# A change to a kernel

A Trainium2 kernel in Tile. Each change is traced through the code before it is run; then its result is given, and at the end why.

## The inputs

The reference program's inputs, by name, type and shape:

~~~text
x: float32 [4096, 256]
adj: float32 [4096, 4096]
L0_gnn_W: float32 [256, 256]
L0_gnn_b: float32 [256]
L0_gnn_a: float32 [8, 64]
L1_gnn_weight: float32 [256, 256]
L1_gnn_bias: float32 [256]
L2_gnn_W1: float32 [64, 256]
L2_gnn_W2: float32 [64, 64]
L2_gnn_W3: float32 [64, 256]
L2_gnn_U1: float32 [2, 256, 256]
L2_gnn_U2: float32 [2, 256, 256]
L2_gnn_ln_g: float32 [256]
L2_gnn_ln_b: float32 [256]
L3_gnn_W: float32 [512, 256]
L3_gnn_b: float32 [256]
~~~

## The kernel

This version passes the check below. Parts that the changes do not touch are left out, as marked.

~~~python
import math
from contextlib import ExitStack
import concourse.bass as bass
import concourse.tile as tile
from concourse import mybir
from concourse._compat import with_exitstack
from concourse.masks import make_identity
F32 = mybir.dt.float32
I32 = mybir.dt.int32
F32R = mybir.dt.float32r
BF16 = mybir.dt.bfloat16
FP8 = mybir.dt.float8e4
U8 = mybir.dt.uint8
# ... lines 14 to 18 left out
PSUM = bass.MemoryType.PSUM
DRAM = bass.MemoryType.DRAM
P = 128
# ... lines 22 to 36 left out
class Net:
    def __init__(self, ctx, tc, args, out):
        self.ctx, self.tc, self.nc, self.out = ctx, tc, tc.nc, out
        self.__dict__.update(args)
        self.N, self.D = self.x.shape
        self.NB = self.N // P
        assert self.D == 256 and self.N % 1024 == 0 and self.N <= 4096
        self.rows = lambda a: a.rearrange("(b p) d -> p b d", p=P)
    def constants(self):
        nc = self.nc
        pool = self.ctx.enter_context(self.tc.tile_pool(name="const", bufs=1))
        self.ident = pool.tile([P, P], F32, name="ident")
# ... lines 49 to 72 left out
    def transposed(self, psum, pool, src, name, bufs=2, out=None):
# ... lines 74 to 77 left out
        for c in range(2):
            ps = psum.tile([P, 512], F32, name="ps_tp")
# ... lines 80 to 92 left out
    def split(self, dst, src):
        self.nc.scalar.copy(dst[:, 0, :], src)
        self.nc.vector.tensor_sub(dst[:, 1, :], src, dst[:, 0, :].bitcast(F32))
    def open_x(self):
        pool = self.ctx.enter_context(self.tc.tile_pool(name="x", bufs=1, side="right"))
        self.X = pool.tile([P, self.NB, self.D], F32, name="X")
    def open_split(self):
        pool = self.ctx.enter_context(self.tc.tile_pool(name="split", bufs=1))
        self.XD = pool.tile([P, self.NB, 2, self.D], F32R, name="XD")
    def out_space(self):
        pool = self.ctx.enter_context(self.tc.tile_pool(name="xos", bufs=1, space=DRAM))
        self.xo = pool.tile([self.NB, P, 2, self.D], F32, name="xo")
        self.xd = pool.tile([self.NB, P, 2, self.D], F32, name="xd")
    def adj_space(self):
        N, NB = self.N, self.NB
        pool = self.ctx.enter_context(self.tc.tile_pool(name="adjs", bufs=1, space=DRAM))
        self.IT = min(1024, N)
        self.nad = pool.tile([N // self.IT, P, NB, self.IT], U8, name="nad")
        self.adjs = pool.tile([self.NB, P, self.NB, P], F32, name="adjs")
    def keep(self, pool, a, b, g, G=8):
        nc = self.nc
        to = self.adjs[b, :, g * G:(g + 1) * G, :]
        k = b - g * G
        if not 0 <= k < G:
            nc.sync.dma_start(to, a.bitcast(F32))
            return
        own = pool.tile([P, P], F32R, name="adj_own")
        nc.gpsimd.tensor_add(own, a[:, k, :].bitcast(F32), self.ident)
        nc.sync.dma_start(to[:, k, :], own.bitcast(F32))
        for part in (slice(0, k), slice(k + 1, G)):
            if part.start < part.stop:
                nc.sync.dma_start(to[:, part, :], a[:, part, :].bitcast(F32))
    def adj_product(self, pool, ps, b, rhs, bufs=3, G=4):
        nc = self.nc
        for g in range(self.NB // G):
            a = pool.tile([P, G, P], F32R, name="adj_piece", bufs=bufs)
            nc.sync.dma_start(a.bitcast(F32), self.adjs[bass.ds(b, 1), :, g * G:(g + 1) * G, :].rearrange("o p g i -> (o p) g i"))
            for k in range(G):
                jc = g * G + k
                nc.tensor.matmul(ps, a[:, k, :], rhs(jc).rearrange("p s d -> p (s d)"),
                                 start=(jc == 0), stop=(jc == self.NB - 1))
            yield
    def bytes_of(self, pool, b, G=8):
        nas = []
        for g in range(self.NB // G):
            na = pool.tile([P, G, self.IT], U8, name="na", bufs=2 * (self.NB // G))
# ... lines 139 to 149 stand in the diff
            edges = nas[g][:, :, at:at + P].bitcast(FP8)
            if g % 2:
                nc.scalar.mul(a, edges, 2.0 ** 5)
            else:
                nc.vector.tensor_scalar_mul(a, edges, 2.0 ** 5)
            pieces.append(a)
        return pieces
    def layer0(self):
        nc, tc, NB, D, N = self.nc, self.tc, self.NB, self.D, self.N
        H, C = 8, 32
        C1 = C + 1
        IT = min(1024, N)
        Q = IT // P
        keep = self.ctx.enter_context(tc.tile_pool(name="l0k", bufs=1, space=DRAM))
        self.fits = keep.tile([1, 1], I32, name="fits")
        with ExitStack() as ctx:
            pool = ctx.enter_context(tc.tile_pool(name="l0", bufs=1))
            dram = ctx.enter_context(tc.tile_pool(name="l0d", bufs=1, space=DRAM))
            both = pool.tile([P, NB, 2, H], F32, name="both")
            lp, lc = both[:, :, 0, :], both[:, :, 1, :]
            nlc = pool.tile([P, NB, H], F32, name="nlc")
            fac = pool.tile([P, 4, NB, H], F32, name="fac")
            lpd = dram.tile([H, N], F32, name="lpd")
            def row_logits(t, h, it):
                nc.gpsimd.dma_start(t, bass.AP(tensor=lpd.tensor, offset=lpd.offset + h * N + it * IT, ap=[[0, P], [1, IT]]))
                return t
            first = pool.tile([P, IT], F32, name="lpb0")
            nad = self.nad
# ... lines 178 to 180 left out
            self.sums0(both, nlc, fac, lpd, nad, zd, gmd, lambda: row_logits(first, 0, 0))
            self.open_x()
            self.load1()
            X, xr = self.X, self.rows(self.x)
            gp = ctx.enter_context(tc.tile_pool(name="l0gm", bufs=1))
            work = ctx.enter_context(tc.tile_pool(name="l0w", bufs=2))
            psum = ctx.enter_context(tc.tile_pool(name="l0ps", bufs=2, space=PSUM))
            K = 4
            gm = gp.tile([P, NB, H // 2, 6 * C1], BF16, name="gm")
            na = gp.tile([P, NB, IT], U8, name="na")
            later = []
            per_head = Q // 2 // (H // 2)
            for half in range(2):
                for it in range(N // IT):
                    i0 = it * Q
                    for g in range(NB // K):
                        nc.sync.dma_start(na[:, g * K:(g + 1) * K], nad[it, :, g * K:(g + 1) * K, :])
                        if it == 0:
                            nc.sync.dma_start(gm[:, g * K:(g + 1) * K], gmd[half, :, g * K:(g + 1) * K])
                    if half:
                        nc.sync.dma_start(X[:, i0:i0 + Q, :], xr[:, i0:i0 + Q, :])
# ... lines 202 to 263 left out
        with self.tc.If(self.nc.values_load(self.fits, min_val=0, max_val=1) == 0):
            self.general0()
    def factors0(self, wp, ps, both, nlc, fac):
        nc, NB = self.nc, self.NB
# ... lines 268 to 273 left out
        pt = ps.tile([P, 512], F32, name="ps_tp")
# ... lines 275 to 281 left out
        pb = ps.tile([P, 512], F32, name="ps_tp")
        nc.tensor.matmul(pb[:, :3 * H], one, diag, start=True, stop=True)
        big = wp.tile([P, 3, H], F32, name="big")
# ... lines 285 to 303 left out
    def sums0(self, both, nlc, fac, lpd, nad, zd, gmd, then):
        nc, tc, NB, D, N = self.nc, self.tc, self.NB, self.D, self.N
# ... lines 306 to 308 left out
        IT = min(1024, N)
        with ExitStack() as ctx:
            wp = ctx.enter_context(tc.tile_pool(name="l0a", bufs=1))
            work = ctx.enter_context(tc.tile_pool(name="l0aw", bufs=2))
            pre = ctx.enter_context(ExitStack())
            ps = pre.enter_context(tc.tile_pool(name="l0aps", bufs=1, space=PSUM))
# ... lines 315 to 338 left out
            for b in range(0, NB, 2):
# ... lines 340 to 360 left out
                pl = ps.tile([P, 512], F32, name="ps_tp")
# ... lines 362 to 406 left out
            G = 4
            for b in range(0, NB, 2):
                it, i = divmod(b * P, IT)
# ... lines 410 to 441 left out
    def general0(self):
        nc, tc, NB, D, X = self.nc, self.tc, self.NB, self.D, self.X
        H, C = 8, 32
        C1 = C + 1
        IT = 512
        Q = IT // P
        G = min(8, NB)
        with ExitStack() as ctx:
# ... lines 450 to 458 left out
            with ExitStack() as pre:
                wp = pre.enter_context(tc.tile_pool(name="l0pre", bufs=1))
                ps = pre.enter_context(tc.tile_pool(name="l0ps", bufs=2, space=PSUM))
# ... lines 462 to 488 left out
            ep = ctx.enter_context(tc.tile_pool(name="l0e", bufs=2))
# ... lines 490 to 493 left out
            with tc.For_i(0, NB, Q) as i0:
# ... lines 495 to 545 left out
                def attend(h, bc, e0):
                    po = ps_o.tile([C1, IT], F32, name="po")
                    for g in range(NB // 2):
                        e1 = ep.tile([P, 2, IT], F32, name="e1", bufs=3)
                        e2 = ep.tile([P, 2, IT], F32, name="e2", bufs=2)
# ... lines 551 to 576 left out
                ahead = largest(0)
                for h in range(H):
                    now, ahead = ahead, (largest(h + 1) if h + 1 < H else None)
                    attend(h, *now)
                xs = X[:, bass.ds(i0, Q), :]
# ... lines 582 to 584 left out
    def load1(self):
        self.ctx1 = ExitStack()
        pool = self.pool1 = self.ctx1.enter_context(self.tc.tile_pool(name="l1", bufs=1, side="right"))
        self.weight1, self.bias1 = self.load_w(pool, self.w1, "w1"), self.load_row(pool, self.b1, "bias1")
    def layer1(self):
        nc, tc, NB, D, X = self.nc, self.tc, self.NB, self.D, self.X
        with self.ctx1 as ctx:
            pool, w1, bias, dg = self.pool1, self.weight1, self.bias1, self.diagr
            work = ctx.enter_context(tc.tile_pool(name="l1w", bufs=2))
            psum = ctx.enter_context(tc.tile_pool(name="l1ps", bufs=2, space=PSUM))
            XD = self.XD
            for g in range(NB // 4):
                xT = self.transposed(psum, work, X[:, 4 * g:4 * g + 4, :], "xT")
                for q in range(4):
                    ps = psum.tile([P, 512], F32, name="ps_sup")
                    for c in range(2):
                        nc.tensor.matmul(ps[:, :D], xT[:, c, q * P:(q + 1) * P], w1[:, c, :],
                                         start=(c == 0), stop=(c == 1))
                    self.split(XD[:, 4 * g + q], ps[:, :D])
            pd = psum.tile([P, 512], F32, name="ps_sup")
            for jc in range(NB):
                nc.tensor.matmul(pd, dg[:, jc:jc + 1].to_broadcast([P, P]), XD[:, jc].rearrange("p s d -> p (s d)"),
                                 start=(jc == 0), stop=(jc == NB - 1))
            row = pool.tile([P, D], F32, name="row1")
            nc.vector.tensor_add(row, pd[:, :D], bias)
            nc.vector.tensor_add(row, row, pd[:, D:])
            nas = []
            ahead = self.adj_pieces(work, nas, 0)
            for b in range(NB):
                ps = psum.tile([P, 512], F32, name="ps_adj")
                now, ahead = ahead, None
                for g, a in enumerate(now):
                    self.keep(work, a, b, g)
                    for k in range(8):
                        jc = g * 8 + k
                        nc.tensor.matmul(ps, a[:, k, :], XD[:, jc].rearrange("p s d -> p (s d)"),
                                         start=(jc == 0), stop=(jc == NB - 1))
                if b + 1 < NB:
                    ahead = self.adj_pieces(work, nas, b + 1)
                xb = X[:, b:b + 1, :]
                nc.vector.tensor_add(xb[:, 0], xb[:, 0], ps[:, :D])
                nc.vector.tensor_add(xb[:, 0], xb[:, 0], ps[:, D:])
                nc.vector.tensor_add(xb[:, 0], xb[:, 0], row)
                self.layernorm(work, xb, xb)
                nc.gpsimd.dma_start(self.xd[b, :, 0, :], xb[:, 0])
    def layer2(self):
        nc, tc, NB, D, X, N = self.nc, self.tc, self.NB, self.D, self.X, self.N
# ... lines 632 to 646 stand in the diff
            w1 = pre[:A, 320:576].rearrange("p (c m) -> p c m", c=2)
            for t, w in ((aw1, self.aw1t), (aw3, self.aw3t)):
                nc.scalar.dma_start(t, w.rearrange("(c p) m -> p c m", p=P))
            nc.scalar.dma_start(aw2, self.aw2t)
            for c in range(2):
                pt = psum.tile([P, 512], F32, name="ps_tp")
                nc.tensor.transpose(pt[:A, :P], aw1[:, c, :], self.ident)
                nc.scalar.copy(w1[:, c, :], pt[:A, :P])
            for c in range(2):
                pt = psum.tile([P, 512], F32, name="ps_tp")
# ... lines 657 to 661 left out
            nc.vector.tensor_scalar_add(rdeg, self.deg, 1.0)
            nc.vector.reciprocal(rdeg, rdeg)
            start = pool.tile([P, 2], I32, name="start")
            nc.vector.memset(start[:, 0:1], LEAST_BITS)
# ... lines 666 to 672 stand in the diff
                nc.vector.memset(cs[:, i:i + 1], v)
            spread = pool.tile([P, NB], F32, name="spread")
            hvar = pool.tile([P, NB], F32, name="hvar")
            rsp = pool.tile([P, NB], F32, name="rsp")
# ... lines 677 to 679 left out
            above = pool.tile([P, NB], F32, name="above")
# ... lines 681 to 683 left out
            M = N // 256
            T = N // 512
            tin = pool.tile([P, NB, T], BF16, name="tin")
            tto = pool.tile([P, NB, T], BF16, name="tto")
            qd = dram.tile([P, 2, N], F32, name="qd")
# ... lines 689 to 692 left out
            xtd = dram.tile([NB, P, 2, D], F32, name="xtd")
            rowd = dram.tile([1, NB + 1], I32, name="rowd")
            XD = self.XD
            def at(b):
                return bass.ds(b, 1)
            def held(step, b, n):
                src = X if step else es[1].rearrange("p (b d) -> p b d", d=D)
                b = b if step else b % 16
                return src[:, b:b + n, :].rearrange("p q (c m) -> p q c m", c=2)
            def keys(step, src):
                ws, _, qs = es
# ... lines 704 to 708 left out
                sums = kept[A:A + 1, 400:528].rearrange("p (s m) -> p s m", s=2)
                qps = [t[A:, c:c + 1024].rearrange("p (s m) -> p s m", s=2) for t, c in ((kept, 1024), (ws, 3072))]
                for s in range(2):
                    nc.vector.tensor_copy(id2[:, s, :], self.ident[:A, :A])
                nc.vector.tensor_copy(mom1[:, :A], self.ident[:A, :A])
                nc.vector.memset(kr[:, :, A:A + 1], 1.0)
                for g in range(NB // 4):
                    yield
                    xT = held(step, 4 * g, 4)
                    pl = psum.tile([P, 2, 512], F32, name="ps_logit", bufs=2)
                    for c in range(2):
                        for q in range(4):
                            nc.tensor.transpose(pl[:, c, q * P:(q + 1) * P], src[:, 4 * g + q, c * P:(c + 1) * P], self.ident)
                    nc.scalar.copy(xT.rearrange("p q c m -> p c q m"), pl.rearrange("p c (q m) -> p c q m", q=4))
                    cols = slice(g * 512, (g + 1) * 512)
                    pk = psum.tile([P, 512], F32, name="ps_tp")
# ... lines 725 to 728 left out
                    nc.scalar.copy(qs[A:, cols], pk[A:, :])
                    qp = qps[g % 2]
                    nc.scalar.copy(qp[:, 0].bitcast(F32R), pk[A:, :])
                    nc.vector.tensor_sub(qp[:, 1].bitcast(F32R), qs[A:, cols], qp[:, 0])
                    pr = psum.tile([P, 512], F32, name="ps_tp")
                    for q in range(4):
                        nc.tensor.transpose(pr[:, q * A:(q + 1) * A], qs[:A, g * 512 + q * P:g * 512 + (q + 1) * P],
                                            self.ident[:A, :A])
# ... lines 737 to 740 left out
                pm = ps1.tile([P, 512], F32, name="ps_r")
                for b in range(NB):
                    nc.tensor.matmul(pm[:A + 1, :A + 1], kr[:, b, :], kr[:, b, :], start=(b == 0), stop=(b == NB - 1))
                nc.vector.tensor_scalar_mul(mom1[:, A:], pm[:A, :A + 1], 1.0 / N)
                nc.vector.tensor_copy(sums[:, 0], pm[A:A + 1, :A])
                nc.vector.tensor_scalar_mul(sums[:, 1], sums[:, 0], -1.0 / N / N)
                pc = psum.tile([P, 512], F32, name="ps_tp")
                nc.tensor.matmul(pc[:, :2 * A + 1], id2.rearrange("p s m -> p (s m)"), mom1, start=True, stop=True)
                nc.vector.tensor_copy(mom, pc[:, :2 * A + 1])
                for c in range(N // 1024):
# ... lines 751 to 753 left out
                    nc.scalar.copy(kT[:A, cols], kc)
                    nc.vector.tensor_sub(kT[A:, cols], kc, kT[:A, cols].bitcast(F32))
                pc = psum.tile([P, 512], F32, name="ps_tp")
                nc.tensor.matmul(pc[:A, :A], sums[:, 0], sums[:, 1], start=True, stop=True)
                nc.vector.tensor_add(mom1[:, A:2 * A], mom1[:, A:2 * A], pc[:A, :A])
                pc = psum.tile([P, 512], F32, name="ps_tp")
# ... lines 760 to 762 left out
            def spreads(step, mom, qs, qg):
                for g in range(NB // 4):
                    pg = psum.tile([P, 512], F32, name="ps_tp")
# ... lines 766 to 771 left out
                    nc.scalar.copy(t, pg[:, :, :A])
                    nc.vector.tensor_mul(t, t, pg[:, :, A:])
                    nc.vector.tensor_reduce(hvar[:, 4 * g:4 * g + 4], t, AX.X, ALU.add)
                nc.vector.tensor_scalar_max(hvar, hvar, 1e-6)
                nc.scalar.activation(lnr, hvar, AF.Ln)
                nc.scalar.activation(spread, lnr, AF.Exp, scale=0.5)
                nc.scalar.activation(rsp, lnr, AF.Exp, scale=-0.5)
                nc.scalar.activation(lnr, lnr, AF.Identity, scale=0.5, bias=cs[:, 0:1])
                if step == 0:
                    nc.vector.tensor_scalar(hvar, hvar, 0.5, -0.7, op0=ALU.mult, op1=ALU.add)
                    nc.vector.tensor_scalar_add(qsp, spread, QUANTILE[-1])
                else:
# ... lines 784 to 790 stand in the diff
                    for s in range(2):
# ... lines 792 to 802 stand in the diff
            def fma(out, x, scale, bias, func=AF.Identity):
                nc.scalar.activation(out, x, func, scale=scale, bias=bias)
                return out
            def evaluate(name, e, c, bufs=1):
                S = small(name, bufs=bufs)
                junk = work.tile([P, N], BF16, name="v", bufs=1)
                nc.vector.scalar_tensor_tensor(junk, e, c, e, op0=ALU.is_ge, op1=ALU.mult, accum_out=S)
                return S
            def queries(b):
                q = work.tile([P, 2, P], F32R, name="q", bufs=2)
                nc.sync.dma_start(q.bitcast(F32), qd[:, :, b * P:(b + 1) * P])
# ... lines 814 to 820 stand in the diff
                above = ABOVE[step]
                e = es[b % 3][:, :N]
                Z = Zs[:, b:b + 1]
                t = small("t")
                z = small("z")
                if step == 0:
                    nc.scalar.activation(t, Z, AF.Ln, scale=(1 - TOP_P) / N)
# ... lines 828 to 832 left out
                else:
                    nc.scalar.activation(t, Z, AF.Ln, scale=1 / N)
# ... lines 835 to 838 left out
                nc.scalar.activation(c1, z, AF.Exp, scale=spread[:, b:b + 1])
                nc1 = small("nc1")
                nc.scalar.mul(nc1, c1, -1.0)
                yield
# ... lines 843 to 849 left out
                def rest(k):
                    if k == 0:
                        nc.scalar.activation(z, z, AF.Square)
                        fma(ri, z, 0.5, lnr[:, b:b + 1], AF.Exp)
# ... lines 854 to 865 left out
                if b < 2:
                    for k in range(4):
                        rest(k)
                    junk = work.tile([P, N], BF16, name="v", bufs=1)
                    nc.vector.scalar_tensor_tensor(junk, e, c1, e, op0=ALU.is_ge, op1=ALU.mult, accum_out=S1)
                else:
                    fs = small("fs", 4)
                    for s in range(2):
                        for i, f in ((0, AF.Relu), (2, AF.Sign)):
                            ja = work.tile([P, HALF], U8, name="ja", bufs=1)
                            nc.scalar.activation(ja, e[:, s * HALF:(s + 1) * HALF], f, bias=nc1,
                                                 accum_out=fs[:, i + s:i + s + 1])
# ... lines 878 to 904 left out
            def nucleus(step, b, c, low, far, thr, pm=None, gw=None, sq=None):
                e = es[b % 3][:, :N]
                Z = Zs[:, b:b + 1]
# ... lines 908 to 921 left out
                for s in range(2):
                    v = work.tile([P, HALF], F32, name="v", bufs=1)
                    ec = e[:, s * HALF:(s + 1) * HALF]
                    nc.vector.scalar_tensor_tensor(v, ec, hi, ec, op0=ALU.is_lt, op1=ALU.mult,
                                                   accum_out=sb[:, s:s + 1])
# ... lines 927 to 929 left out
                    yield
                c8 = cand.rearrange("p (j k) -> p j k", k=8)
                nc.vector.tensor_reduce(hids[:, b:b + 1], c8[:, :, 7], AX.X, ALU.max)
# ... lines 933 to 940 left out
                yield
# ... lines 942 to 949 left out
                nc.vector.tensor_reduce(cut, tmp, AX.X, ALU.max)
                kept = small("kept", TOPS, 1)
                nc.vector.tensor_scalar(kept, bef[:, :TOPS], thr, None, op0=ALU.is_lt)
                nc.vector.scalar_tensor_tensor(tmp, top, cut, kept, op0=ALU.is_equal, op1=ALU.mult, accum_out=K)
                r = small("inv", bufs=3)
                nc.vector.tensor_mul(tmp, kept, bef[:, 1:])
                nc.vector.tensor_reduce(r, tmp, AX.X, ALU.max)
# ... lines 957 to 961 left out
                nc.vector.tensor_reduce(nxt, tmp, AX.X, ALU.min)
                nc.vector.tensor_tensor(nxt, nxt, hi, ALU.min)
                nc.vector.tensor_scalar(rest, cand, cut, None, op0=ALU.is_equal)
                with nc.allow_low_precision(reason="counts up to 16"):
                    nc.vector.tensor_reduce(tin[:, b, :], rest.rearrange("p (j k) -> p j k", k=16), AX.X, ALU.add)
# ... lines 967 to 971 left out
                yield
                for j in range(T):
                    ec = e[:, j * 512:(j + 1) * 512]
                    nc.vector.scalar_tensor_tensor(ec, ec, edge[:, j:j + 1], ec, op0=ALU.is_ge, op1=ALU.mult)
                return r
            def reload(src, a, b):
# ... lines 978 to 984 stand in the diff
                            e2, Z = exact_scores(b)
                            r2 = exact_nucleus(e2, Z)
                            if step == 1:
                                finish(b, whole(closing(b, attention(e2), r2, bases(b))))
                            else:
                                store(b, attention(e2), r2)
                    with tc.If(nc.values_load(row[:, NB - 1:NB], min_val=0, max_val=1) == 0):
                        if step == 1:
                            e2, Z = exact_scores(NB - 1)
                            r2 = exact_nucleus(e2, Z)
                            nc.scalar.mul(h[:, 0], attention(e2)[:, :D], r2)
                        else:
# ... lines 997 to 1003 stand in the diff
                nc.vector.tensor_scalar(tmp, Zs, 1e30, None, op0=ALU.is_lt)
                nc.vector.scalar_tensor_tensor(ok, Zs, 1e-20, tmp, op0=ALU.is_gt, op1=ALU.mult)
                nc.vector.scalar_tensor_tensor(ok, cuts, 0.0, ok, op0=ALU.is_gt, op1=ALU.mult)
# ... lines 1007 to 1012 left out
                nc.vector.tensor_sub(tin, tto, tin)
                flat = lambda t: t.rearrange("p b m -> p (b m)")
                nc.vector.tensor_scalar(flat(tto), flat(tto), 0.0, None, op0=ALU.is_gt)
# ... lines 1016 to 1021 stand in the diff
                nc.vector.tensor_reduce(each, pt[:NB, :P], AX.X, ALU.min)
                pt = psum.tile([P, 512], F32, name="ps_tp")
                nc.tensor.transpose(pt[:1, :NB], each, self.ident[:NB, :NB])
                row = work.tile([1, NB + 1], I32, name="row", bufs=1)
                nc.vector.tensor_copy(row[:, :NB], pt[:1, :NB])
                nc.vector.tensor_reduce(row[:, NB:], pt[:1, :NB], AX.X, ALU.min)
                nc.sync.dma_start(rowd, row)
                return rowd
            def exact_scores(b, e=None):
                q = work.tile([P, 2, P], F32R, name="q", bufs=2)
# ... lines 1032 to 1038 stand in the diff
                Z = work.tile([P, 1], F32, name="Z", bufs=1)
                nc.scalar.activation(e, e, AF.Exp, bias=nb, accum_out=Z)
                return e, Z
            def exact_nucleus(e, Z):
                CH = 1024
                thr = work.tile([P, 1], F32, name="thr", bufs=1)
                nc.vector.tensor_scalar_mul(thr, Z, TOP_P)
                junk = work.tile([P, N], BF16, name="v", bufs=1)
                t, cand = start[:, 0:1], start[:, 1:2]
                for bit in range(FREE_BITS - 1, -1, -1):
                    S = work.tile([P, 1], F32, name="S", bufs=1)
                    nc.vector.scalar_tensor_tensor(junk, e, cand.bitcast(F32), e, op0=ALU.is_ge, op1=ALU.mult,
                                                   accum_out=S)
# ... lines 1052 to 1060 left out
                S = work.tile([P, 1], F32, name="S", bufs=1)
                nc.vector.scalar_tensor_tensor(junk, e, tf, e, op0=ALU.is_gt, op1=ALU.mult, accum_out=S)
# ... lines 1063 to 1067 left out
                sums = work.tile([P, N // CH], F32, name="sums", bufs=1)
                before = -1.0
                for c in range(N // CH):
# ... lines 1071 to 1080 left out
                    nc.vector.scalar_tensor_tensor(ec, eq, lim[:, 1:2], ec, op0=ALU.mult, op1=ALU.add,
                                                   accum_out=sums[:, c:c + 1])
                r = work.tile([P, 1], F32, name="r", bufs=1)
                nc.vector.tensor_reduce(r, sums, AX.X, ALU.add)
# ... lines 1085 to 1087 left out
            def turn(e, g):
                pt = psum.tile([P, 512], F32, name="ps_tp")
                for k in range(4):
                    jc = 4 * g + k
                    nc.tensor.transpose(pt[:, k * P:(k + 1) * P], e[:, jc * P:(jc + 1) * P], self.ident)
# ... lines 1093 to 1101 left out
                pa = ps1.tile([P, 512], F32, name="ps_a")
# ... lines 1103 to 1106 left out
                pr = ps1.tile([P, 512], F32, name="ps_r")
# ... lines 1108 to 1147 left out
            def result(steps):
                try:
                    next(steps)
                except StopIteration as end:
                    return end.value
            def whole(steps):
                while True:
                    try:
                        next(steps)
                    except StopIteration as end:
                        return end.value
# ... lines 1159 to 1169 left out
            def bank():
                return psum.tile([P, 512], F32, name="ps_tp")
            def project(step, b):
                two = slice(b, b + 2)
                rows = lambda t: t.rearrange("b p d -> p b d")
                pl = psum.tile([P, 2, 512], F32, name="ps_logit", bufs=2)
# ... lines 1176 to 1186 left out
                for q in range(2):
                    for c in range(2):
                        nc.tensor.matmul(pl[:, q, :], xT[:, q, c, :], wt[:, c].rearrange("p k m -> p (k m)"),
                                         start=(c == 0), stop=(c == 1))
                xb = work.tile([P, 2, D], F32, name="xb", bufs=2)
                if step == 0:
                    nc.scalar.copy(XD[:, two, 0, :], pl[:, :, :D])
                    nc.scalar.copy(xb, pl[:, :, D:])
                    nc.vector.tensor_sub(XD[:, two, 1, :], pl[:, :, :D], XD[:, two, 0, :].bitcast(F32))
                    nc.scalar.dma_start(rows(pd[two]), xb)
                    xs = work.tile([P, 2, D], F32, name="part", bufs=1)
                    nc.gpsimd.tensor_add(xs, X[:, two, :], affine.unsqueeze(1).to_broadcast([P, 2, D]))
                    nc.gpsimd.dma_start(rows(xd[two, :, 1, :]), xs)
                else:
                    nc.sync.dma_start(xb, rows(xd[two, :, 0, :]))
                    nc.scalar.copy(X[:, two, :], pl[:, :, :D])
                    xs = work.tile([P, 2, D], F32, name="part", bufs=1)
                    nc.scalar.copy(xs, pl[:, :, D:])
# ... lines 1205 to 1210 left out
            def closing(b, pa, r, xb, hand=None, queue=nc.scalar):
# ... lines 1212 to 1214 left out
                if hand:
                    hand(h)
                    yield
                nc.gpsimd.tensor_add(hb, hb, xb[:, 0])
                yield
# ... lines 1220 to 1222 left out
                yield
                self.layernorm(work, h, h, nc.gpsimd)
                yield
                queue.dma_start(xo[at(b), :, 0].rearrange("o p d -> (o p) d"), hb)
                return h
            def ahead3(b, h, pz, last=False, queue=nc.scalar):
                part = XD[:, b] if last else work.tile([P, 2, D], F32, name="part", bufs=1).bitcast(F32R)
                nc.scalar.copy(part[:, 0], pz[:, D:])
                nc.scalar.copy(h[:, 0], pz[:, :D])
                nc.vector.tensor_sub(part[:, 1], pz[:, D:], part[:, 0].bitcast(F32))
                yield
                if not last:
                    queue.dma_start(xtd[at(b)].rearrange("o p s d -> (o p) s d"), part.bitcast(F32))
                queue.dma_start(xo[at(b), :, 1].rearrange("o p d -> (o p) d"), h[:, 0])
            def finish(b, h, last=False):
                whole(ahead3(b, h, weighted(turned(h[:, 0], bank()), bank()), last))
            def weights(step):
                ut = (self.u1t, self.u2t)[step]
# ... lines 1241 to 1246 stand in the diff
                if step == 0:
                    found = keys(0, X)
                found = whole(found)
                whole(scores(0, queries(0)))
# ... lines 1251 to 1253 left out
                for b in range(0, NB, 2):
                    if b == 16:
                        whole(scores(1, queries(1)))
                        guess = drained(guessed(step, 1))
                    if edge:
                        v = result(edge)
# ... lines 1260 to 1268 left out
                pr = whole(diffusion(step, 0))
                whole(diffused(step, 0, pr, xb))
                whole(keep(step, 0, xb))
                pr = whole(diffusion(step, 1))
                aTs = [turn(es[0], g) for g in range(2)]
                q, xb = queries(2), base(step, 1)
                xc, pa, done, guessing = None, None, {}, iter(())
                pieces = (0, 0, 2, 1, 2, 1, 2, 0) if step == 0 else (0, 0, 2, 1, 1, 2, 1, 1)
                with tc.manual_schedule(engines={ET.PE, ET.Activation, ET.DVE, ET.Pool}):
                    for b in range(NB - 1):
                        ahead = b + 2 < NB
                        edge = nucleus(step, b + 1, *guess)
                        if ahead:
# ... lines 1282 to 1287 stand in the diff
                                    if step == 0:
                                        store(b - 1, pa, rs.pop(b - 1))
                                    else:
                                        close = closing(b - 1, pa, rs.pop(b - 1), xc, queue=nc.gpsimd)
                                        next(close)
                                difs = diffused(step, b + 1, pr, xb)
                                next(difs)
                                kept = keep(step, b + 1, xb)
                                pa = ps1.tile([P, 512], F32, name="ps_a")
                                if not ahead:
                                    whole(guessing)
                                    guessing = iter(())
                            if s < 2 and ahead:
                                next(score)
                                if s == 0:
                                    whole(guessing)
                                    guessing = guessed(step, b + 2)
                                next(score)
                                if s == 1:
                                    next(score, None)
                            if step == 1 and b - 2 in done:
                                if s == 2:
                                    pl = psum.tile([P, 2, 512], F32, name="ps_logit", bufs=2)
# ... lines 1311 to 1317 stand in the diff
                            if s == 3 and step == 1 and b - 2 in done:
                                put = ahead3(b - 2, done.pop(b - 2), pz, queue=nc.gpsimd)
                                next(put)
                            if s in (1, 3, 7) and close:
                                v = result(close)
                                if s == 7:
                                    done[b - 1] = v
                            if s in (2, 4, 6):
                                result(kept)
                            if s == 6 and put:
                                whole(put)
                            if s == 2 and ahead and b + 3 < NB:
                                q = queries(b + 3)
                            if s == 6:
                                if ahead:
# ... lines 1333 to 1335 left out
                            if s >= 2 and ahead:
                                guess = next(guessing)
                            if s < 6:
                                v = result(edge)
                                if v is not None:
                                    rs[b + 1] = v
                            if s == 0:
# ... lines 1343 to 1352 stand in the diff
                                reload((xfd, xtd)[step], 0, NB - 4)
                b = NB - 1
                r = rs.pop(b)
                flag = nc.values_load(row[:, NB:], min_val=0, max_val=1)
                if step == 0:
                    store(b - 1, pa, rs.pop(b - 1))
                    mend(step, row, flag, es[b % 3][:, :N], r)
                else:
                    close = closing(b - 1, pa, rs.pop(b - 1), xc)
                    next(close)
                    finish(b - 2, done.pop(b - 2))
                pa = ps1.tile([P, 512], F32, name="ps_a")
                aTs = [turn(es[b % 3], 0)]
                if step == 0:
                    found = keys(1, X)
                    next(found)
                for g in range(8):
                    if g < 7:
                        aTs.append(turn(es[b % 3], g + 1))
                    gather(pa, aTs.pop(0), g)
                    if step == 0:
                        to = min(4 * g + 4, NB - 1)
                        nc.sync.dma_start(X[:, 4 * g:to, :], xad[4 * g:to].rearrange("b p d -> p b d"))
                        if g > 1:
                            next(found)
                    elif g == 4:
                        finish(b - 1, whole(close))
                if step == 0:
                    nc.scalar.mul(X[:, b, :], pa[:, :D], r)
                    reload(xfd, NB - 4, NB)
                else:
# ... lines 1384 to 1417 stand in the diff
                nc.scalar.mul(low, ps[:, D:], rdeg[:, b:b + 1])
                nc.vector.tensor_add(x[:, 1], x[:, 1], bias)
                h = work.tile([P, 1, D], F32, name="h")
                nc.vector.tensor_add(x[:, 1], x[:, 1], low)
                nc.vector.scalar_tensor_tensor(h[:, 0], ps[:, :D], rdeg[:, b:b + 1], x[:, 1], op0=ALU.mult, op1=ALU.add)
                nc.vector.scalar_tensor_tensor(h[:, 0], h[:, 0], 0.0, x[:, 0], op0=ALU.max, op1=ALU.add)
# ... lines 1424 to 1440 stand in the diff
    net.constants()
    net.adj_space()
    net.out_space()
# ... lines 1444 to 1449 left out
def kernel(**inputs):
    import numpy as np
    import concourse.bacc as bacc
    from concourse.bass_utils import run_bass_kernel_spmd
# ... lines 1454 to 1485 left out
~~~

## The check

Each version is built for the chip and then run in the instruction-level simulator with its race detector on. The run must end, and the outputs must be finite and agree with the reference within bounds. A version can fail by a data race, a semaphore race, a deadlock, NaN or inf, wrong values, a read of memory that it has not written, or a refusal by the build. The simulator fills memory that was never written with NaN and refuses most reads of bytes that still belong to an earlier tile. Tile gives a tile its slot at its first write; tiles of one tag take their slots in the order in which the code first writes them, while other ready work may be reordered; a deadlock over slots is found when the kernel is built. The race detector takes semaphore waits and drains, with what follows from them, as order. Queue order serves between TensorE's matmuls and transposes, except in the row-tile case below; on another engine it does not order a compute instruction's write after an earlier compute instruction's read, whatever the distance. It also counts as data races, when nothing orders them, two engines on one PSUM bank and 32-partition quadrant, reads included; two matmuls from different row tiles of one tiling mode into one bank and quadrant; and two Pool instructions in which different Q7 cores both read or both write the same 16 partitions, the cores being counted from each operand's start partition. A wait on an engine's compute instruction covers its earlier compute instructions. Most reads of SBUF or PSUM bytes last written under another tensor's name are refused, padding included.

## Change 1, to the kernel above

~~~diff
--- before.py
+++ after.py
@@ -139,11 +139,11 @@
             self.nc.scalar.dma_start(na, self.nad[b * P // self.IT, :, g * G:(g + 1) * G, :])
             nas.append(na)
         return nas
-    def adj_pieces(self, pool, nas, b, G=8):
+    def adj_pieces(self, pool, nas, b, G=8, load=None):
         nc = self.nc
         at = b * P % self.IT
         if at == 0:
-            nas[:] = self.bytes_of(pool, b)
+            nas[:] = (load or self.bytes_of)(pool, b)
         pieces = []
         for g in range(self.NB // G):
             a = pool.tile([P, G, P], F32R, name="adj_piece", bufs=2 * (self.NB // G))
@@ -632,15 +632,18 @@
         A = 64
         HALF = N // 2
         with ExitStack() as ctx:
-            pool = ctx.enter_context(tc.tile_pool(name="l2", bufs=1))
-            work = ctx.enter_context(tc.tile_pool(name="l2w", bufs=2))
-            psum = ctx.enter_context(tc.tile_pool(name="l2ps", bufs=2, space=PSUM))
-            ps1 = ctx.enter_context(tc.tile_pool(name="l2ps1", bufs=1, space=PSUM))
+            big = ExitStack()
+            rows2 = big.enter_context(tc.tile_pool(name="l2", bufs=1))
+            pool = ctx.enter_context(tc.tile_pool(name="l2s", bufs=1, side="right"))
+            work = ctx.enter_context(tc.tile_pool(name="l2w", bufs=2, side="right"))
+            self.ctx3 = ExitStack()
+            psum = self.psum2 = self.ctx3.enter_context(tc.tile_pool(name="l2ps", bufs=2, space=PSUM))
+            ps1 = self.ps2 = self.ctx3.enter_context(tc.tile_pool(name="l2ps1", bufs=1, space=PSUM))
             dram = ctx.enter_context(tc.tile_pool(name="l2d", bufs=1, space=DRAM))
             xo = self.xo
             wt = pool.tile([P, 2, 2, D], F32, name="wt")
             wkq = pool.tile([P, 2, 2, A], F32, name="wkq")
-            es = [pool.tile([P, 4096], F32, name=f"e{i}") for i in range(3)]
+            es = [rows2.tile([P, 4096], F32, name=f"e{i}") for i in range(3)]
             pre = es[0]
             aw1, aw3 = (pre[:, i * 128:(i + 1) * 128].rearrange("p (c m) -> p c m", c=2) for i in range(2))
             aw2 = pre[:A, 256:256 + A]
@@ -666,7 +669,7 @@
             nc.vector.memset(start[:, 1:2], LEAST_BITS | 1 << (FREE_BITS - 1))
             ones = pool.tile([P, 1], F32, name="ones")
             nc.vector.memset(ones, 1.0)
-            kT = pool.tile([P, N], F32R, name="kT")
+            kT = rows2.tile([P, N], F32R, name="kT")
             consts = [math.log(math.sqrt(2 * math.pi) / N), *QUANTILE, -FEW, 0.5 * N, 14.0, 0.75, 0.5, 400.0, CENTRAL[1], -400.0]
             cs = pool.tile([P, len(consts)], F32, name="cs")
             for i, v in enumerate(consts):
@@ -784,7 +787,7 @@
                     nc.vector.tensor_scalar_mul(hvar, hvar, -0.5)
                     nc.vector.tensor_mul(hvar, hvar, rsp)
                     nc.vector.tensor_scalar(qsp, spread, CENTRAL[2], CENTRAL[3], op0=ALU.mult, op1=ALU.add)
-            def product(q, out, **exp):
+            def product(q, out, sums):
                 e2 = out.rearrange("p (c n) -> p c n", n=1024)
                 for c in range(HALF // 512):
                     pl = psum.tile([P, 2, 512], F32, name="ps_logit", bufs=2)
@@ -792,11 +795,7 @@
                         for t in range(2):
                             nc.tensor.matmul(pl[:, s, :], q[:, t, :], kT[:, (2 * c + s) * 512:(2 * c + s + 1) * 512],
                                              start=(t == 0), stop=(t == 1))
-                    to = e2[:, c]
-                    if exp:
-                        nc.scalar.activation(to, pl.rearrange("p s n -> p (s n)"), AF.Exp, accum_out=exp["sums"][:, c:c + 1])
-                    else:
-                        nc.scalar.copy(to, pl.rearrange("p s n -> p (s n)"))
+                    nc.scalar.activation(e2[:, c], pl.rearrange("p s n -> p (s n)"), AF.Exp, accum_out=sums[:, c:c + 1])
                     yield
             def small(name, n=1, bufs=1):
                 return work.tile([P, n], F32, name=name, bufs=bufs)
@@ -814,7 +813,7 @@
                 return q
             def scores(b, q):
                 zp = small("zp", HALF // 512, bufs=2)
-                yield from product(q, es[b % 3][:, :N], sums=zp)
+                yield from product(q, es[b % 3][:, :N], zp)
                 zj = small("zj", HALF // 512)
                 nc.scalar.activation(zj, zp, AF.Identity, accum_out=Zs[:, b:b + 1])
             def guessed(step, b):
@@ -978,7 +977,7 @@
                 for k in range(a, b, 4):
                     to = min(k + 4, b)
                     nc.sync.dma_start(XD[:, k:to].bitcast(F32), src[k:to].rearrange("b p s d -> p b s d"))
-            def mend(step, row, flag, e, r, h=None):
+            def mend(step, row, flag, e, r, h=None, pairs=None):
                 with tc.If(flag == 0):
                     with tc.For_i(0, NB - 1, 1) as b:
                         with tc.If(nc.values_load(row[:, at(b)], min_val=0, max_val=1) == 0):
@@ -997,7 +996,8 @@
                             e2, Z = exact_scores(NB - 1, e)
                             nc.vector.tensor_copy(r, exact_nucleus(e2, Z))
                     if step == 1:
-                        reload(xtd, 0, NB - 1)
+                        reload(xtd, 0, NB - 4)
+                        whole(both(pairs))
             def settled():
                 ok = work.tile([P, NB], F32, name="okay", bufs=1)
                 tmp = work.tile([P, NB], F32, name="okt", bufs=1)
@@ -1016,6 +1016,7 @@
                 nc.vector.scalar_tensor_tensor(flat(tto), flat(tin), 0.0, flat(tto), op0=ALU.is_lt, op1=ALU.mult)
                 nc.vector.tensor_reduce(tmp, tto, AX.X, ALU.max)
                 nc.vector.scalar_tensor_tensor(ok, tmp, 0.0, ok, op0=ALU.is_equal, op1=ALU.mult)
+                yield
                 pt = psum.tile([P, 512], F32, name="ps_tp")
                 nc.tensor.transpose(pt[:NB, :P], ok, self.ident)
                 each = work.tile([NB, 1], F32, name="each", bufs=1)
@@ -1032,7 +1033,11 @@
                 nc.sync.dma_start(q.bitcast(F32), qd[:, :, bass.ds(b * P, P)])
                 if e is None:
                     e = es[(NB - 2) % 3][:, :N]
-                whole(product(q, e))
+                for c in range(N // 512):
+                    pl = bank()
+                    for t in range(2):
+                        nc.tensor.matmul(pl, q[:, t, :], kT[:, c * 512:(c + 1) * 512], start=(t == 0), stop=(t == 1))
+                    nc.scalar.copy(e[:, c * 512:(c + 1) * 512], pl)
                 nb = work.tile([P, 1], F32, name="nb", bufs=1)
                 nc.vector.tensor_reduce(nb, e, AX.X, ALU.max)
                 nc.vector.tensor_scalar(nb, nb, -1.0, LOG_LIFT, op0=ALU.mult, op1=ALU.add)
@@ -1241,6 +1246,23 @@
                 for i in range(2):
                     nc.scalar.dma_start(wt[:, :, i], ut[1 - i].rearrange("(c p) m -> p c m", p=P))
                 nc.scalar.dma_start(affine, row_broadcast((self.ln_b, self.ln_g)[step], D))
+            def early(ps, b, groups):
+                for g in groups:
+                    a = work.tile([P, 4, P], F32R, name="adj_piece", bufs=3)
+                    nc.sync.dma_start(a.bitcast(F32), self.adjs[b, :, 4 * g:4 * g + 4, :])
+                    k = b - 4 * g
+                    if 0 <= k < 4:
+                        nc.gpsimd.tensor_sub(a[:, k, :], a[:, k, :].bitcast(F32), self.ident)
+                    for k in range(4):
+                        jc = 4 * g + k
+                        if jc == NB - 1:
+                            yield a
+                        nc.tensor.matmul(ps, a[:, k, :], XD[:, jc].rearrange("p s d -> p (s d)"),
+                                         start=(jc == 0), stop=(jc == NB - 1))
+                    yield
+            def both(pairs):
+                for b in range(2):
+                    yield from early(pairs[:, b], b, range(7))
             weights(0)
             for step in range(2):
                 nc.scalar.preload_act_table_set("natural_log_exp_and_others")
@@ -1282,6 +1304,10 @@
                             score = scores(b + 2, q)
                             beside = diffusion(step, b + 2)
                         close, kept, put = None, None, None
+                        if step == 1 and not ahead:
+                            pairs = psum.tile([P, 2, 512], F32, name="ps_logit", bufs=2)
+                            beside = both(pairs)
+                            pieces = (0, 2, 2, 2, 2, 2, 2, 2)
                         for s in range(8):
                             if s == 0:
                                 if b:
@@ -1311,7 +1337,7 @@
                                     xT = turned(done[b - 2][:, 0], pl[:, 0])
                                 elif s == 3:
                                     pz = weighted(xT, pl[:, 1])
-                            if ahead:
+                            if ahead or step == 1:
                                 for _ in range(pieces[s]):
                                     next(beside)
                             gather(pa, aTs.pop(0), s)
@@ -1343,10 +1369,13 @@
                                 whole(difs)
                             if s == 4 and not ahead:
                                 row = settled()
+                                next(row)
                             if s < 6:
                                 aTs.append(turn(es[b % 3], s + 2))
                             elif ahead:
                                 aTs.append(turn(es[(b + 1) % 3], s - 6))
+                        if not ahead:
+                            row = result(row)
                         if ahead:
                             pr = result(beside)
                             if b + 3 == NB:
@@ -1384,34 +1413,62 @@
                     hand = []
                     close = closing(b, pa, r, bases(b), hand.append)
                     next(close)
-                    mend(step, row, flag, None, None, *hand)
+                    mend(step, row, flag, None, None, *hand, pairs)
+                    big.close()
+                    self.begin3()
+                    third = ps1.tile([P, 512], F32, name="ps_r")
+                    beside = early(third, 2, range(8))
+                    for g in range(7):
+                        next(beside)
                     reload(xtd, NB - 4, NB - 1)
+                    rests = [early(pairs[:, k], k, (7,)) for k in range(2)] + [beside]
+                    for t in rests:
+                        next(t)
                     finish(b, whole(close), True)
+                    for t in rests:
+                        next(t)
+                    self.early3 = pairs[:, 0], pairs[:, 1], third
+    def begin3(self):
+        nc, NB = self.nc, self.NB
+        work = self.work3 = self.ctx3.enter_context(self.tc.tile_pool(name="l3w", bufs=2))
+        def load(pool, b, G=8):
+            it = b * P // self.IT
+            nas = []
+            for g in range(NB // G):
+                if it % 2:
+                    na = pool.tile([P, G, self.IT], U8, name="na", bufs=NB // G)
+                else:
+                    na = self.X[:, g * G:(g + 1) * G, :].rearrange("p b d -> p (b d)").bitcast(U8)
+                    na = na.rearrange("p (k i) -> p k i", k=G)
+                nc.scalar.dma_start(na, self.nad[it, :, g * G:(g + 1) * G, :])
+                nas.append(na)
+            return nas
+        nas = load(work, 0)
+        self.pieces3 = lambda b: self.adj_pieces(work, nas, b, load=load)
+        self.ahead3 = {b: self.pieces3(b) for b in (3, 4)}
     def layer3(self):
         nc, tc, NB, D = self.nc, self.tc, self.NB, self.D
         G = 8
-        with ExitStack() as ctx:
-            pool = ctx.enter_context(tc.tile_pool(name="l3", bufs=1))
-            work = ctx.enter_context(tc.tile_pool(name="l3w", bufs=2))
-            psum = ctx.enter_context(tc.tile_pool(name="l3ps", bufs=4, space=PSUM))
+        with self.ctx3 as ctx:
+            pool = ctx.enter_context(tc.tile_pool(name="l3", bufs=1, side="right"))
+            work = ctx.enter_context(tc.tile_pool(name="l3s", bufs=2, side="right"))
             bias = self.load_row(pool, self.b3, "bias3")
             rdeg = pool.tile([P, NB], F32, name="rdeg3")
             nc.vector.tensor_scalar_max(rdeg, self.deg, 1.0)
             nc.vector.reciprocal(rdeg, rdeg)
             out = self.rows(self.out)
-            nas = []
-            def product(ps, a, jc):
-                nc.tensor.matmul(ps, a[jc // G][:, jc % G, :], self.XD[:, jc].rearrange("p s d -> p (s d)"),
-                                 start=(jc == 0), stop=(jc == NB - 1))
+            psum, ps1, pieces = self.psum2, self.ps2, self.ahead3
             def products(b):
-                ps = psum.tile([P, 512], F32, name="ps_adj")
+                if b % 4 < 2:
+                    ps = psum.tile([P, 512], F32, name="ps_tp")
+                else:
+                    ps = ps1.tile([P, 512], F32, name=("ps_r", "ps_a")[b % 2])
                 a = pieces.pop(b)
-                for jc in range(NB - 1):
-                    product(ps, a, jc)
-                return b, ps, a
-            def close(b, ps, a, done=False):
-                if not done:
-                    product(ps, a, NB - 1)
+                for jc in range(NB):
+                    nc.tensor.matmul(ps, a[jc // G][:, jc % G, :], self.XD[:, jc].rearrange("p s d -> p (s d)"),
+                                     start=(jc == 0), stop=(jc == NB - 1))
+                return ps
+            def close(b, ps):
                 x = work.tile([P, 2, D], F32, name="x", bufs=3)
                 nc.scalar.dma_start(x, self.xo[b])
                 low = work.tile([P, D], F32, name="low")
@@ -1424,17 +1481,13 @@
                 y = work.tile([P, 1, D], F32, name="y")
                 self.layernorm(work, y, h)
                 nc.scalar.dma_start(out[:, b, :], y[:, 0])
-            pieces = {b: self.adj_pieces(work, nas, b) for b in range(2)}
-            first = [products(b) for b in range(2)]
-            for t in first:
-                close(*t)
-                pieces[t[0] + 2] = self.adj_pieces(work, nas, t[0] + 2)
-            for b in range(2, NB):
-                t = products(b)
-                product(t[1], t[2], NB - 1)
+            for b, ps in enumerate(self.early3):
+                close(b, ps)
+            for b in range(3, NB):
+                ps = products(b)
                 if b + 2 < NB:
-                    pieces[b + 2] = self.adj_pieces(work, nas, b + 2)
-                close(*t, done=True)
+                    pieces[b + 2] = self.pieces3(b + 2)
+                close(b, ps)
 @with_exitstack
 def tile_adj_resnorm(ctx: ExitStack, tc: tile.TileContext, args, out: bass.AP):
     net = Net(ctx, tc, args, out)
~~~

### Trace

1. The diff, in order.
 - `adj_pieces` gains `load`, replacing `bytes_of` when given.
 - `layer2` pools: `es` and `kT` go to `rows2` (left, closed by `big`); `pool` and `work` go to the right side; `psum` and `ps1` go into `self.ctx3`.
 - `product` takes `sums`; `exact_scores` gets its own loop over `bank()`.
 - `mend` gains `pairs`, reloads rows 0 to NB-5 and reruns `both(pairs)`.
 - `settled` becomes a generator with one yield.
 - `early` and `both` are new: tag `adj_piece` in `work`, matmuls into `pairs` or `third`, a Pool `tensor_sub`.
 - Iteration b = NB-2 of step 1 allocates `pairs` (tag `ps_logit`) and steps `both`.
 - The tail closes `big`, calls `begin3`, opens `third` (tag `ps_r`) and finishes three products.
 - `begin3` opens `l3w` and loads edge bytes into views of X.
 - `layer3` takes the old PSUM pools, closes blocks 0 to 2 and then loops b = 3 to NB-1.

2. Sizes. The `es` tiles are 4096 wide, sliced `[:, :N]`, and `range(7)` with `(7,)` covers eight groups of four. That gives NB = 32, N = 4096, IT = 1024, the upper end of the assert, and matches the eight-trip `s` loop.

3. Pool nesting. Left: const, split, `l2`. With `work` moved right, `l2` is the top of the printed left stack when `big.close()` runs. `l3w` then opens there. Right: x, `l2s`, `l2w`; `layer2`'s ctx closes `l2d`, `l2w`, `l2s` in that order, and `layer3` then opens `l3` and `l3s` on the right. `ctx3` holds the PSUM pools, `l3w`, `l3`, `l3s` and unwinds in reverse. Every side stays a stack.

4. Space at the exchange, in bytes per partition. Freed: three `es` of 16384 plus `kT` of 16384 = 65536. `l3w` takes `adj_piece` 8 × 8 × 128 × 4 = 32768 and `na` with `bufs=NB // G` = 4 × 8192 = 32768, also 65536. The new pool fits exactly what was released, while the right side is unchanged. `layer3`'s small tiles come after `l2s` and `l2w` are gone.

5. Is anything of `es` or `kT` used after `big.close()`? Last users are `turn(es[b % 3], ...)` for b = 31 and the `exact_*` calls in `mend`, both earlier in the code. After the close come `reload`, `early`, and `finish`, which takes `h`, `wt` and banks; `wt` is in `pool` and `h` is not in `rows2`. The aw weights in `pre` are early users. The bodies of `weighted` and `turned` are left out. The new tiles overlap released ones, and Tile orders a tile's release after all its accessors.

6. PSUM count. `ps_logit` 2 × 2 banks, `ps_tp` 2, `ps_a` 1, `ps_r` 1: eight, the bank count the Trainium skill gives. `pairs` occupies one `ps_logit` slot from b = 30 to `layer3`. Can another user starve? At b = 30 `scores` does not run; `pl` at `s == 2` needs one slot and comes after the first write to `pairs` at s = 1. Later `exact_scores` formerly used `product`, which rotates both slots; it now uses `bank()`. `finish` also uses `bank()`. One slot remains in any case, so no cycle.

7. Step counts. `both` yields 7 + 7 = 14, since `jc == NB - 1` is never met in groups 0 to 6. The new `pieces` sum to 0 + 7 × 2 = 14, so `next(beside)` never meets StopIteration. In step 0 at b = 30 the guard `if ahead or step == 1` skips it. For `third`: seven nexts cover groups 0 to 6, the eighth stops at `yield a`, the ninth issues jc = 31. The two `(7,)` generators do the same in two. `settled`: `next(row)` stops at the yield, and `result(row)` returns `rowd` from StopIteration. Counts agree.

8. Which XD rows are there? At b = 29 (`b + 3 == NB`) `reload((xfd, xtd)[step], 0, NB - 4)` loads rows 0 to 27. Row 27 of `xtd` was written by `put` for b - 2 = 27 at s = 6 of b = 29, before it. `pr = result(beside)` has ended the diffusion that read old XD. `both` at b = 30 reads jc 0 to 27 only. Rows 28 to 30 are written by `put` at b = 30, `finish(b - 2, ...)` and `finish(b - 1, ...)`, then loaded by `reload(xtd, NB - 4, NB - 1)` before group 7. Row 31 is written by `finish(b, whole(close), True)`, and each jc = 31 matmul is traced after that. Each read follows its write.

9. Accumulation. `start=(jc == 0)` is issued once for each of `pairs[:, 0]`, `pairs[:, 1]` and `third`, all on separate banks. The Trainium skill's page on PSUM says a first matmul clears the bits of its own bank and quadrants only, so long-open groups do not harm each other. If `mend`'s branch runs, on the chip `both(pairs)` restarts with jc = 0 and overwrites. Rows 0 to 27 have been reloaded just before, so the recomputed prefix uses repaired rows.

10. `early`'s operand. `adjs` holds pieces with identity added on the diagonal block (`keep`); `tensor_sub` on `a[:, k, :]` takes it off for g = 0, k = b, in 0 to 2. Subtracting 1 from 2 or 1 is exact. The instruction is SBUF only, all partitions from 0, so legal for Pool, and its shape copies the add in `keep`. The matmul comes after it on the same tile, a tracked dependency. Two Pool instructions starting at partition 0 use the same cores for the same partitions.

11. Slots of `adj_piece` in `work`. `bufs=3`, shape [P, 4, P]: the same as `adj_product`'s defaults. The call in `diffusion` is left out. In the tail three group-7 tiles are held at once, exactly three slots, and nothing else takes the tag before `next(t)` frees them. In the code the order is load, sub (in group 0 only), matmul, next load; each slot wait points to an earlier PE instruction.

12. X as byte storage. X[:, 8 rows, :] is 8 × 256 × 4 = 8192 bytes = 8 × 1024. The view stays under the name X, so no foreign-name read. Earlier readers of X, the `gather` for b = 31 and any attention in `mend`, precede the DMA in code and are tracked. it = 2 (b = 16) overwrites X after pieces up to b = 7 were made from it; pieces 8 to 15 come from `na`. it = 3 refills four `na` slots after b = 15's reads. The size-changing `bitcast(U8)` has no printed precedent; its last dimension is contiguous.

13. `layer3` loop. `ahead3` holds b = 3 and 4: eight pieces in eight slots. `products(3)` pops 3, then `pieces3(5)` takes its slots; the last is b = 29 making 31. Banks: 3 gives `ps_a`, 4 and 5 `ps_tp`, 6 `ps_r`, whose holder `third` was read by `close(2, ...)` earlier. Middle b = 16, 17 take `ps_tp`; last b = 31 takes `ps_a`. No wait points forward.

14. `exact_scores`: eight chunks of 512 columns, each `q[:, t, :]` against `kT[:, c*512:...]`, copied to the same columns. Equivalent to the old `product` without `exp`. `mend(..., *hand, pairs)`: `hand` holds one `h`, so `pairs` lands in its parameter.

15. Weighing. No fault is found in the printed lines. The riskiest new access is `pairs` kept open across `mend` and completed with XD row 31; it is closed by the `yield a` before jc = 31 and by `finish(b, whole(close), True)` between the two rounds of `next(t)`. Residual risk lies in the exact-fit `l3w`, the F32-to-U8 view and the hidden helper bodies. The forecast is a pass.

Verdict before the run: it passes the check (chance of passing: 77 in 100).

### Result

The version passed the check.

## Why change 1 passed

A near version deadlocked:

~~~text
DeadlockException: Deadlock detected!
Tile ps_logit_45163 (needed by I-45134, BassTileLoopBlock from kernel.py::986) is waiting for a slot of tag 'ps_logit' (without tag= or offset=, a tile's tag is its name) of pool 'l2ps' (bufs=2); only 1 of that tag's slots is held (by ps_logit_44654), but this control-flow block can't start until as many are free as its body uses.
Tile adj_piece_46005 (needed by I-46006, InstDMACopy from kernel.py::1252) is waiting for a slot of tag 'adj_piece' (without tag= or offset=, a tile's tag is its name) of pool 'l2w' (bufs=3); all of that tag's slots are held by adj_piece_45986, adj_piece_45993, adj_piece_45999.
[cut]
~~~

From that version to this one:

~~~diff
--- before.py
+++ after.py
@@ -788,5 +788,5 @@
                     nc.vector.tensor_mul(hvar, hvar, rsp)
                     nc.vector.tensor_scalar(qsp, spread, CENTRAL[2], CENTRAL[3], op0=ALU.mult, op1=ALU.add)
-            def product(q, out, **exp):
+            def product(q, out, sums):
                 e2 = out.rearrange("p (c n) -> p c n", n=1024)
                 for c in range(HALF // 512):
@@ -796,9 +796,5 @@
                             nc.tensor.matmul(pl[:, s, :], q[:, t, :], kT[:, (2 * c + s) * 512:(2 * c + s + 1) * 512],
                                              start=(t == 0), stop=(t == 1))
-                    to = e2[:, c]
-                    if exp:
-                        nc.scalar.activation(to, pl.rearrange("p s n -> p (s n)"), AF.Exp, accum_out=exp["sums"][:, c:c + 1])
-                    else:
-                        nc.scalar.copy(to, pl.rearrange("p s n -> p (s n)"))
+                    nc.scalar.activation(e2[:, c], pl.rearrange("p s n -> p (s n)"), AF.Exp, accum_out=sums[:, c:c + 1])
                     yield
             def small(name, n=1, bufs=1):
@@ -818,5 +814,5 @@
             def scores(b, q):
                 zp = small("zp", HALF // 512, bufs=2)
-                yield from product(q, es[b % 3][:, :N], sums=zp)
+                yield from product(q, es[b % 3][:, :N], zp)
                 zj = small("zj", HALF // 512)
                 nc.scalar.activation(zj, zp, AF.Identity, accum_out=Zs[:, b:b + 1])
@@ -1038,5 +1034,9 @@
                 if e is None:
                     e = es[(NB - 2) % 3][:, :N]
-                whole(product(q, e))
+                for c in range(N // 512):
+                    pl = bank()
+                    for t in range(2):
+                        nc.tensor.matmul(pl, q[:, t, :], kT[:, c * 512:(c + 1) * 512], start=(t == 0), stop=(t == 1))
+                    nc.scalar.copy(e[:, c * 512:(c + 1) * 512], pl)
                 nb = work.tile([P, 1], F32, name="nb", bufs=1)
                 nc.vector.tensor_reduce(nb, e, AX.X, ALU.max)
~~~

The place most likely to break was the `ps_logit` tag, two slots, with `pairs` holding one from the last pass of the `b` loop through `mend` to `layer3`. The block that the message names is a loop, `mend`'s `For_i`, and by the message such a block "can't start until as many are free as its body uses".

In the near version `exact_scores` ran `whole(product(q, e))`, whose `pl` is `name="ps_logit", bufs=2`; the body therefore wanted both slots while `ps_logit_44654` held one: by the printed lines `pairs`, the only `ps_logit` tile used both before and after the block. `pairs` is released only after its group-7 matmuls, which are traced after the block and write the banks that `both(pairs)` writes inside `mend`'s `If` behind the loop, so they stay behind it: a cycle. The second line, three held `adj_piece` tiles, is likely the consequence: pieces that `early` loads in code after the loop wait for matmuls held up behind it. They are not the group-7 pieces, of which there are only three, while the message asks for a fourth tile.

The passing version writes `pl = bank()` in `exact_scores`, a `ps_tp` tile, so no printed line of the block takes `ps_logit`. In the kernel before the change `product` inside the block was harmless, since no `ps_logit` tile was held across it. The deciding rule comes from the message. The cycle is found while building, so nothing reaches a chip.

The trace in hindsight. Step 6 decided it: it notes that `exact_scores` now uses `bank()`, which is what keeps the block off `ps_logit`, though it does not state the rule about blocks. Its "One slot remains in any case, so no cycle" is false as a reason: the near version also had one of two slots free and deadlocked, because the block needs as many as its body uses. Step 14 calls the new loop "Equivalent to the old `product` without `exp`"; that holds for values, but the slot tag differs, and that difference decides the case. Steps 5 and 11 leaned on left-out bodies (`weighted`, `turned`, `diffusion`). The pass settles, for the build and simulator, the exact-fit `l3w` (65536 bytes against 65536) and the `bitcast(U8)` view.

To carry over. When a change keeps a tile of a tag live across a Tile control-flow block that does not itself use that tile, count the slots of that tag the block's whole body uses and require that many free at its start; one free slot is not enough if the body uses two.
